# A change to a kernel

A Trainium2 kernel in Tile for eight cores. Each change is traced through the code before it is run; then its result is given, and at the end why.

## The inputs

From the reference program:

~~~python
kernel_name = 'mk_metaformer_d1_conv_nchw96_cbf418'
~~~

The reference program's inputs, by name, type and shape, before any split over the cores:

~~~text
x: bfloat16 [4, 96, 256, 256]
L0_conv_Wv: bfloat16 [96, 96]
L0_conv_bv: bfloat16 [96]
L0_conv_Wqk: bfloat16 [192, 96]
L0_conv_bqk: bfloat16 [192]
L0_conv_Wm1: bfloat16 [2, 256]
L0_conv_bm1: bfloat16 [256]
L0_conv_Wm2: bfloat16 [256, 3]
L0_conv_bm2: bfloat16 [3]
L0_conv_Wdw: bfloat16 [96, 1, 5, 5]
L0_conv_bdw: bfloat16 [96]
L0_conv_Wp: bfloat16 [96, 96]
L0_conv_bp: bfloat16 [96]
L0_ffn_W1: bfloat16 [384, 96]
L0_ffn_b1: bfloat16 [384]
L0_ffn_W2: bfloat16 [96, 384]
L0_ffn_b2: bfloat16 [96]
~~~

## The kernel

This version passes the check below.

~~~python
import numpy as np
import concourse.bass as bass
from concourse import mybir
from concourse.kernels.custom_comms.mesh import tile_mesh_allgather_device
from concourse.replica_groups import get_cc_xor_peer_info
BF = mybir.dt.bfloat16
F16 = mybir.dt.float16
F32 = mybir.dt.float32
I16 = mybir.dt.int16
I32 = mybir.dt.int32
ALU = mybir.AluOpType
ACT = mybir.ActivationFunctionType
AX = mybir.AxisListType
C = 96
HID = 384
NB = 16
T = 2048
SCALE = 32.0 ** -0.5
CHUNKS = [(s,) for s in range(16)]
EARLY = {"x", "sqa", "rb", "vc", "q", "k", "vt", "P", "am", "av", "ar", "at", "rf", "rbf", "Rb"}
BOUNDS = (float(np.exp(38.0)), float(np.exp(30.0)), 40.0)
MAGIC = 1.5 * 2.0 ** 31
def input_shard_spec():
    return {"x": (("core_a", "core_b"), None, None, None)}
def _consts():
    ident = np.eye(128, dtype=np.float32)
    d = -(np.arange(15) - 7).astype(np.float32)
    v = np.sign(d) * np.log1p(np.abs(d))
    rel = np.stack([np.repeat(v, 15), np.tile(v, 15)]).astype(np.float32)
    p = np.arange(128)
    my, mx, w2 = (p % 64) // 8, p % 8, p // 64
    n = np.arange(64)
    ny, nx = n // 8, n % 8
    same_c = ((mx[:, None] < 4) == (nx[None] < 4)) | (w2[:, None] == 0)
    same_r = (my[:, None] < 4) == (ny[None] < 4)
    sel = np.zeros((128, 16, 32), np.float32)
    for j in range(16):
        sel[p, j, 2 * j + w2] = 1.0
    flags = np.zeros((2, 128), np.float32)
    flags[1] = 1.0
    return ident, rel, same_c.astype(np.float32), (~same_r).astype(np.float32), sel, flags
def kernel(tc, ins, outs):
    nc = tc.nc
    out = outs[0]
    x = ins["x"]
    hh = nc.sync.partition_id() % 2
    hh = nc.sync.snap(hh)
    ident_c, rel_c, samec_c, diffr_c, sel_c, flags_c = _consts()
    d_ident = nc.inline_tensor(ident_c, name="c_ident")
    d_rel = nc.inline_tensor(rel_c, name="c_rel")
    d_samec = nc.inline_tensor(samec_c, name="c_samec")
    d_diffr = nc.inline_tensor(diffr_c, name="c_diffr")
    d_sel = nc.inline_tensor(sel_c.reshape(128, 512), name="c_sel")
    d_flags = nc.inline_tensor(flags_c, name="c_flags")
    from contextlib import ExitStack
    es = ExitStack()
    with es:
        cp = es.enter_context(tc.tile_pool(name="consts", bufs=1))
        pp = es.enter_context(tc.tile_pool(name="psum", bufs=1, space=bass.MemoryType.PSUM))
        dp = es.enter_context(tc.tile_pool(name="dram", bufs=1, space=bass.MemoryType.DRAM))
        def W(shape, dt, tag, bufs=1):
            return (pools.get("guarded") or (wpb if tag in EARLY else pools["late"])).tile(shape, dt, name=tag, tag=tag, bufs=bufs)
        def PS(tag=None, bufs=None, shape=(128, 512), dt=F32):
            n = int(np.prod(shape[1:]))
            v = pp.tile([128, 512 if dt == F32 else 1024], dt, name="bank", tag="bank", bufs=8)[:shape[0], :n]
            if len(shape) == 3:
                v = v.rearrange("p (a b) -> p a b", b=shape[2])
            return v
        ident = cp.tile([128, 128], BF, name="ident")
        idf16 = cp.tile([128, 128], F16, name="idf16")
        sel = cp.tile([128, 16, 32], BF, name="sel")
        flag = cp.tile([128, 1], F32, name="flag")
        nflag = cp.tile([128, 1], F32, name="nflag")
        ones = cp.tile([128, 1], BF, name="ones")
        pools = {}
        es2 = es.enter_context(ExitStack())
        wpb = es2.enter_context(tc.tile_pool(name="early", bufs=1))
        def load_rows(dst, i0, n):
            xi = x[0]
            if i0 + n <= 126:
                nc.sync.dma_start(dst, xi[:, bass.ds(hh * 128 + (2 + i0), n), :])
            elif i0 >= 126:
                nc.sync.dma_start(dst, xi[:, bass.ds(hh * (-128) + (128 + i0 - 126), n), :])
            else:
                k = 126 - i0
                load_rows(dst[:, 0:k], i0, k)
                load_rows(dst[:, k:n], 126, n - k)
        first_x = {}
        for s_ in range(2):
            first_x[s_] = W([C, T], BF, "x", 3)
            load_rows(first_x[s_][:].rearrange("c (r w) -> c r w", w=256), 2 + 8 * s_, 8)
        stage_pool = tc.tile_pool(name="stage", bufs=1)
        sp = stage_pool.__enter__()
        idst = sp.tile([128, 128], F32, name="idst")
        nc.sync.dma_start(idst[:], d_ident[:, :])
        nc.vector.tensor_copy(ident[:], idst[:])
        nc.vector.tensor_copy(idf16[:], idst[:])
        nc.vector.memset(ones[:], 1.0)
        nc.sync.dma_start(flag[:], d_flags[bass.ds(hh, 1), :].rearrange("a p -> p a"))
        nc.vector.tensor_scalar(nflag[:], flag[:], -1.0, 1.0, op0=ALU.mult, op1=ALU.add)
        gacc = cp.tile([128, NB, 6], F32, name="gacc")
        gmax = cp.tile([C, 64], F32, name="gmax")
        gval = cp.tile([128, 3], F32, name="gval")
        glim = cp.tile([128, 3], F32, name="glim")
        gbit = cp.tile([128, 3], BF, name="gbit")
        gmine = cp.tile([1, 16], F32, name="gmine")
        gall = cp.tile([1, 8, 16], F32, name="gall")
        gsum = cp.tile([1, 1], F32, name="gsum")
        gint = cp.tile([1, 1], I32, name="gint")
        nc.gpsimd.memset(gmax[:], 0.0)
        nc.gpsimd.memset(gval[:], 0.0)
        nc.gpsimd.memset(gmine[:], 0.0)
        for i, b in enumerate(BOUNDS):
            nc.gpsimd.memset(glim[:, i:i + 1], b)
        wT = {}
        for nm, key, bkey, r0 in (("q", "L0_conv_Wqk", "L0_conv_bqk", 0), ("k", "L0_conv_Wqk", "L0_conv_bqk", 96), ("v", "L0_conv_Wv", "L0_conv_bv", 0)):
            raw = sp.tile([C, C], BF, name="raw" + nm)
            nc.sync.dma_start(raw[:], ins[key][r0:r0 + C, :])
            s = sp.tile([C, 1], F32, name="rs" + nm)
            nc.vector.tensor_reduce(s[:], raw[:], AX.X, ALU.add)
            nc.vector.tensor_scalar(s[:], s[:], -1.0 / C, None, op0=ALU.mult)
            cen = sp.tile([C, C], F16, name="cen" + nm)
            nc.vector.tensor_scalar(cen[:], raw[:], s[:, 0:1], None, op0=ALU.add)
            ps = PS(shape=(C, C))
            nc.tensor.matmul(ps[:], cen[:], idf16[:C, :C], start=True, stop=True)
            w = cp.tile([128, C], F16, name="wT" + nm)
            nc.vector.memset(w[C:128, :], 0.0)
            nc.vector.tensor_copy(w[:C, :], ps[:])
            br = sp.tile([C + 1, C], BF, name="br" + nm)
            nc.sync.dma_start(br[C:C + 1, :], ins[bkey][r0:r0 + C].rearrange("(a o) -> a o", a=1))
            nc.vector.tensor_copy(w[C:C + 1, :], br[C:C + 1, :])
            wT[nm] = w
        rawp = sp.tile([C, C], BF, name="rawp")
        nc.sync.dma_start(rawp[:], ins["L0_conv_Wp"][:, :])
        ps = PS(shape=(C, C))
        nc.tensor.matmul(ps[:], rawp[:], ident[:C, :C], start=True, stop=True)
        wpT = cp.tile([128, C], BF, name="wpT")
        nc.vector.memset(wpT[C:128, :], 0.0)
        nc.vector.tensor_copy(wpT[:C, :], ps[:])
        bdw = sp.tile([C, 1], BF, name="bdw")
        nc.sync.dma_start(bdw[:], ins["L0_conv_bdw"][:].rearrange("(o a) -> o a", a=1))
        bpr = sp.tile([C, 1], BF, name="bpr")
        nc.sync.dma_start(bpr[:], ins["L0_conv_bp"][:].rearrange("(o a) -> o a", a=1))
        ps = PS(shape=(C, 1))
        nc.tensor.matmul(ps[:], wpT[:C, :], bdw[:], start=True, stop=True)
        cvec = cp.tile([C, 1], F32, name="cvec")
        nc.vector.tensor_tensor(cvec[:], ps[:], bpr[:], op=ALU.add)
        def q_mul_tile(dst_f16, src):
            nc.vector.tensor_copy(dst_f16, src)
            nc.vector.tensor_scalar(dst_f16.bitcast(I16), dst_f16.bitcast(I16), MAGIC, MAGIC, op0=ALU.add, op1=ALU.subtract)
        w1T = cp.tile([128, HID], F16, name="w1T")
        nc.vector.memset(w1T[C:128, :], 0.0)
        w2T = cp.tile([128, 3, C], F16, name="w2T")
        for i in range(3):
            r = sp.tile([128, C], BF, name="w1r%d" % i)
            nc.sync.dma_start(r[:], ins["L0_ffn_W1"][i * 128:(i + 1) * 128, :])
            rq = sp.tile([128, C], F16, name="w1q%d" % i)
            q_mul_tile(rq[:], r[:])
            ps = PS(shape=(C, 128), dt=F16)
            nc.tensor.transpose(ps[:], rq[:], idf16[:])
            nc.vector.tensor_copy(w1T[:C, i * 128:(i + 1) * 128], ps[:])
        r = sp.tile([C, HID], BF, name="w2r")
        nc.sync.dma_start(r[:], ins["L0_ffn_W2"][:, :])
        rq = sp.tile([C, HID], F16, name="w2q")
        q_mul_tile(rq[:], r[:])
        for i in range(3):
            ps = PS(shape=(128, C), dt=F16)
            nc.tensor.transpose(ps[:], rq[:, i * 128:(i + 1) * 128], idf16[:C, :C])
            nc.vector.tensor_copy(w2T[:, i, :], ps[:])
        b1 = cp.tile([128, 3], F32, name="b1")
        b2 = cp.tile([C, 1], F32, name="b2")
        b1r = sp.tile([128, 3], BF, name="b1r")
        nc.sync.dma_start(b1r[:], ins["L0_ffn_b1"][:].rearrange("(i p) -> p i", p=128))
        b1h = sp.tile([128, 4], F16, name="b1h")
        nc.vector.tensor_copy(b1h[:, 0:3], b1r[:])
        b2r = sp.tile([C, 1], BF, name="b2r")
        nc.sync.dma_start(b2r[:], ins["L0_ffn_b2"][:].rearrange("(p a) -> p a", a=1))
        nc.vector.tensor_copy(b1h[:C, 3:4], b2r[:])
        nc.vector.tensor_scalar(b1h[:, 0:3].bitcast(I16), b1h[:, 0:3].bitcast(I16), MAGIC, MAGIC, op0=ALU.add, op1=ALU.subtract)
        nc.vector.tensor_scalar(b1h[:C, 3:4].bitcast(I16), b1h[:C, 3:4].bitcast(I16), MAGIC, MAGIC, op0=ALU.add, op1=ALU.subtract)
        nc.vector.tensor_copy(b1[:], b1h[:, 0:3])
        nc.vector.tensor_copy(b2[:], b1h[:C, 3:4])
        relt = sp.tile([2, 225], F32, name="relt")
        nc.sync.dma_start(relt[:], d_rel[:, :])
        wm1r = sp.tile([2, 256], BF, name="wm1r")
        nc.sync.dma_start(wm1r[:], ins["L0_conv_Wm1"][:, :])
        wm1 = sp.tile([2, 256], F32, name="wm1")
        nc.vector.tensor_copy(wm1[:], wm1r[:])
        bm1r = sp.tile([128, 2], BF, name="bm1r")
        nc.sync.dma_start(bm1r[:], ins["L0_conv_bm1"][:].rearrange("(i p) -> p i", p=128))
        bm1 = sp.tile([128, 2], F32, name="bm1")
        nc.vector.tensor_copy(bm1[:], bm1r[:])
        wm2r = sp.tile([128, 2, 3], BF, name="wm2r")
        nc.sync.dma_start(wm2r[:], ins["L0_conv_Wm2"][:, :].rearrange("(i p) h -> p i h", p=128))
        wm2 = sp.tile([128, 2, 3], F16, name="wm2")
        nc.vector.tensor_copy(wm2[:], wm2r[:])
        bm2r = sp.tile([128, 3], BF, name="bm2r")
        nc.sync.dma_start(bm2r[:], ins["L0_conv_bm2"][:].partition_broadcast(128))
        hid = sp.tile([128, 2, 15, 15], F32, name="hid")
        for i in range(2):
            ps = PS(shape=(128, 225))
            nc.tensor.matmul(ps[:], wm1[:, i * 128:(i + 1) * 128], relt[:], start=True, stop=True)
            nc.scalar.activation(hid[:, i].rearrange("p a b -> p (a b)"), ps[:], ACT.Relu, bias=bm1[:, i:i + 1])
        h8 = sp.tile([128, 2, 2, 8, 15, 8], F16, name="h8")
        for b0 in range(8):
            nc.vector.tensor_copy(h8[:, 0, :, b0], hid[:, :, :, b0:b0 + 8])
            nc.vector.tensor_tensor(h8[:, 1, :, b0], hid[:, :, :, b0:b0 + 8], h8[:, 0, :, b0], op=ALU.subtract)
        mc = sp.tile([128, 64], F32, name="mc")
        mr_ = sp.tile([128, 64], F32, name="mr_")
        nc.sync.dma_start(mc[:], d_samec[:, :])
        nc.sync.dma_start(mr_[:], d_diffr[:, :])
        EB = cp.tile([128, 4, 3, 64], BF, name="EB")
        def bias_table():
            psb = PS(shape=(64, 64, 3))
            for n in range(64):
                ny, nx = n // 8, n % 8
                for i in range(4):
                    nc.tensor.matmul(psb[:, n, :], h8[:, i // 2, i % 2, 7 - nx, 7 - ny:15 - ny, :].rearrange("p a b -> p (a b)"), wm2[:, i % 2, :], start=(i == 0), stop=(i == 3))
            bsum = sp.tile([128, 64, 3], F32, name="bsum")
            nc.vector.tensor_tensor(bsum[:64], psb[:], bm2r[:64].unsqueeze(1).to_broadcast([64, 64, 3]), op=ALU.add)
            psb = PS(shape=(128, 64, 3))
            nc.tensor.matmul(psb[64:128].rearrange("p n h -> p (n h)"), idst[:64, :64], bsum[:64].rearrange("p n h -> p (n h)"), start=True, stop=True)
            nc.vector.tensor_copy(bsum[64:128], psb[64:128])
            bh = sp.tile([128, 3, 64], F32, name="bh")
            bt3 = sp.tile([128, 3, 64], F32, name="bt3")
            lbs = [sp.tile([128, 3, 64], F32, name="lb%d" % i) for i in range(3)]
            rowf = sp.tile([128, 64], F32, name="rowf")
            nc.vector.tensor_scalar(rowf[:], mr_[:], flag[:, 0:1], None, op0=ALU.mult)
            nc.vector.tensor_scalar(rowf[:], rowf[:], -1.0, 1.0, op0=ALU.mult, op1=ALU.add)
            nc.vector.tensor_copy(bh[:], bsum[:].rearrange("p n h -> p h n"))
            b3 = [128, 3, 64]
            nc.vector.tensor_reduce(gval[:, 2:3], bh[:].rearrange("p h n -> p (h n)"), AX.X, ALU.max)
            nc.gpsimd.dma_start(LBd[:, 0], bh[:])
            both = sp.tile([128, 64], F32, name="both")
            nc.vector.tensor_tensor(both[:], mc[:], rowf[:], op=ALU.mult)
            nc.scalar.activation(EB[:, 0].rearrange("p h n -> p (h n)"), bh[:].rearrange("p h n -> p (h n)"), ACT.Exp)
            for i, m_ in ((1, mc), (2, rowf), (3, both)):
                nc.vector.tensor_scalar(m_[:], m_[:], 100.0, -100.0, op0=ALU.mult, op1=ALU.add)
                bt3 = lbs[i - 1]
                nc.vector.tensor_tensor(bt3[:], bh[:], m_[:].unsqueeze(1).to_broadcast(b3), op=ALU.add)
                nc.gpsimd.dma_start(LBd[:, i], bt3[:])
                nc.scalar.activation(EB[:, i].rearrange("p h n -> p (h n)"), bt3[:].rearrange("p h n -> p (h n)"), ACT.Exp)
        sels = sp.tile([128, 16, 32], F32, name="sels")
        nc.sync.dma_start(sels[:].rearrange("p a b -> p (a b)"), d_sel[:, :])
        nc.vector.tensor_copy(sel[:], sels[:])
        wdr = sp.tile([C, 5, 5], BF, name="wdr")
        nc.sync.dma_start(wdr[:].rearrange("c a b -> c (a b)"), ins["L0_conv_Wdw"][:, 0, :, :].rearrange("c a b -> c (a b)"))
        Z = [dp.tile([C, 6, 20, 16, 2], BF, name="Zd%d" % i) for i in range(2)]
        def put_z(i, w):
            wi = sp.tile([C, 6, 20, 16, 2], BF, name="wi%d" % i)
            for pq in range(2):
                nc.vector.tensor_copy(wi[:, :, :, :, pq], w[:, pq:pq + 6])
            nc.sync.dma_start(Z[i][:].rearrange("c d r s q -> c (d r s q)"), wi[:].rearrange("c d r s q -> c (d r s q)"))
        wz = sp.tile([C, 7, 20, 16], BF, name="wz")
        wf = wz[:].rearrange("c d r s -> c d (r s)")
        nc.vector.memset(wz[:], 0.0)
        for dx in range(5):
            for dy in range(5):
                d = 5 - dx
                o = 16 * dy
                nc.vector.tensor_copy(wf[:, d, o:o + 15 * 17 + 1:17], wdr[:, dy, dx:dx + 1].to_broadcast([C, 16]))
        put_z(0, wz)
        CW = cp.tile([128, 3, 32, 128], BF, name="CWt")
        def load_cw(zt, r0, r1, g0=0, g1=32):
            for c_ in range(3):
                for par in range(2):
                    p0 = c_ * 40 + par
                    for t in range(3):
                        d = 3 - 2 * (t - 1) - par
                        m0 = c_ * 32
                        src = zt[:, d, r0:r1].rearrange("(g c) r s q -> c r g (s q)", c=3)[c_]
                        nc.sync.dma_start(CW[p0 + 2 * r0:p0 + 2 * r1 - 1:2, t, g0:g1, m0:m0 + 32], src[:, g0:g1])
        def late_taps():
            wl = sp.tile([C, 7, 20, 16], BF, name="wl")
            nc.vector.tensor_copy(wl[:].rearrange("c d r s -> c (d r s)"), wz[:].rearrange("c d r s -> c (d r s)"))
            for (r, s) in ((14, 10), (14, 11), (15, 11), (12, 12), (13, 12), (13, 13)):
                nc.vector.tensor_scalar(wl[:, :, r, s], wl[:, :, r, s], nflag[:C, 0:1], None, op0=ALU.mult)
            wfl = sp.tile([C, 5, 5], F32, name="wfl")
            nc.vector.tensor_scalar(wfl[:], wdr[:], flag[:C, 0:1], None, op0=ALU.mult)
            for (r, s, dy) in ((12, 10, 4), (11, 11, 4), (12, 11, 3), (15, 12, 1), (16, 12, 0), (15, 13, 0)):
                for dx in range(5):
                    d = 5 - dx
                    nc.vector.tensor_tensor(wl[:, d, r, s:s + 1], wl[:, d, r, s:s + 1], wfl[:, dy, dx:dx + 1], op=ALU.add)
            put_z(1, wl)
            stage_pool.__exit__(None, None, None)
            pools["late"] = es2.enter_context(tc.tile_pool(name="late", bufs=1, reuse_waits="tile"))
        LBd = dp.tile([128, 4, 3, 64], F32, name="LBd")
        Vd = dp.tile([C, 132, 2, 130], BF, name="Vd")
        CVd = [dp.tile([C, 16, 2, 128], BF, name="CVd%d" % u) for u in range(8)]
        r1d = [dp.tile([16, 128], F16, name="r1d%d" % s) for s in range(17)]
        r2d = [dp.tile([16, 128], F16, name="r2d%d" % s) for s in range(16)]
        Rd = [dp.tile([C, 64], BF, name="Rd%d" % s) for s in range(16)]
        every = [nc.dram_tensor("every%d" % c, [8, C, len(bs) * T], BF) for c, bs in enumerate(CHUNKS)]
        mhalf = cp.tile([128, 16], F32, name="mhalf")
        nc.vector.memset(mhalf[:], -0.5)
        xs_t = [cp.tile([128, T], F16, name="xs%d" % i) for i in range(2)]
        ao_t = [cp.tile([128, 8, 256], BF, name="ao%d" % i) for i in range(5)]
        cv_t = [cp.tile([128, 8, 2, 128], BF, name="cv%d" % i) for i in range(2)]
        xe = sp.tile([128, 1024], F16, name="xe")
        tt_t = [cp.tile([128, T], F16, name="tt%d" % i) for i in range(2)]
        ci_t = cp.tile([128, 32, 130], BF, name="ci")
        for t_ in xs_t + [xe]:
            nc.gpsimd.memset(t_[C:128, :].bitcast(F32), 0.0)
            nc.gpsimd.memset(t_[C:C + 1, :], 1.0)
        def clear_pads():
            nc.gpsimd.memset(CW[:].rearrange("p a b c -> p (a b c)").bitcast(F32), 0.0)
            nc.gpsimd.memset(ci_t[96:128].rearrange("p a b -> p (a b)").bitcast(F32), 0.0)
            for t_ in ao_t:
                nc.gpsimd.memset(t_[C:128].rearrange("p a b -> p (a b)").bitcast(F32), 0.0)
            for t_ in cv_t:
                nc.gpsimd.memset(t_[C:128].rearrange("p a b c -> p (a b c)").bitcast(F32), 0.0)
            for t_ in tt_t:
                nc.gpsimd.memset(t_[C:128, :].bitcast(F32), 0.0)
        cen = cp.tile([C, C], F16, name="cen")
        nc.vector.tensor_scalar(cen[:], idf16[:C, :C], 1.0 / C, None, op0=ALU.subtract)
        def evac(e, o, i):
            if e == "v":
                nc.vector.tensor_copy(o, i)
            else:
                nc.scalar.activation(o, i, ACT.Copy)
        class Stats:
            def __init__(self, xt, sq, nch, eps, dtile, tag):
                self.__dict__.update(xt=xt, sq=sq, nch=nch, eps=eps, dt=dtile, tag=tag)
            def mm(self):
                self.st = st = PS(shape=(128, 2, self.nch))
                for c in range(self.nch):
                    sl = slice(c * 128, (c + 1) * 128)
                    nc.tensor.matmul(st[:, 0, c:c + 1], self.xt[:, sl], ones[:C, :], start=True, stop=True)
                    nc.tensor.matmul(st[:, 1, c:c + 1], self.sq[:, sl], ones[:C, :], start=True, stop=True)
            def small(self):
                nch, tag, st = self.nch, self.tag, self.st
                m = W([128, 16], F32, tag + "m", 2)
                v = W([128, 16], F32, tag + "v", 2)
                self.rr = rr = W([128, 32], F16, tag + "r", 2)
                nc.vector.tensor_scalar(m[:, :nch], st[:, 0, :], 1.0 / C, None, op0=ALU.mult)
                nc.vector.tensor_tensor(v[:, :nch], m[:, :nch], m[:, :nch], op=ALU.mult)
                nc.vector.scalar_tensor_tensor(v[:, :nch], st[:, 1, :], 1.0 / C, v[:, :nch], op0=ALU.mult, op1=ALU.subtract)
                nc.vector.tensor_scalar(v[:, :nch], v[:, :nch], 0.0, self.eps, op0=ALU.max, op1=ALU.add)
                nc.gpsimd.tensor_tensor(rr[:, :nch], v[:, :nch], mhalf[:, :nch], op=ALU.pow)
            def fin(self):
                k = self.nch
                tp = PS(shape=(32, 128), dt=F16)
                nc.tensor.transpose(tp[:k, :], self.rr[:, :k], idf16[:])
                ts = W([32, 128], F16, self.tag + "t", 2)
                nc.vector.tensor_copy(ts[:k, :], tp[:k, :])
                nc.sync.dma_start(self.dt[0:k, :], ts[:k, :])
        def vtile():
            vc = W([C, 2216], BF, "vc", 1)
            def view(o):
                return vc[:, o:o + 2080].rearrange("c (r q i) -> c r q i", q=2, i=130)
            return vc, view
        def v_store(vc, view, n, dst_rows):
            nc.gpsimd.tensor_copy(view(0)[:, :n, :, 1:3], view(129)[:, :n, :, 0:2])
            v = view(0)
            nc.gpsimd.tensor_copy(v[:, :n, 0, 0:1], v[:, :n, 0, 2:3])
            nc.gpsimd.tensor_copy(v[:, :n, 1, 0:1], v[:, :n, 1, 1:2])
            nc.gpsimd.tensor_copy(v[:, :n, 0, 129:130], v[:, :n, 0, 128:129])
            nc.gpsimd.tensor_copy(v[:, :n, 1, 129:130], v[:, :n, 1, 127:128])
            for (i0, k0, m) in dst_rows:
                nc.gpsimd.dma_start(Vd[:, i0:i0 + m].rearrange("c r q i -> c (r q i)"), vc[:, k0 * 260:(k0 + m) * 260])
        class Ln1:
            def __init__(self, loads, nrows, dtile, xs):
                self.n = nrows * 256
                self.dt, self.xs, self.nrows = dtile, xs, nrows
                if "guarded" not in pools and loads[0][1] - 2 in (0, 8):
                    self.xt = first_x[(loads[0][1] - 2) // 8]
                    return
                self.xt = W([C, T], BF, "x", 3)
                xv = self.xt[:, :self.n].rearrange("c (r w) -> c r w", w=256)
                for (k, i0, m) in loads:
                    load_rows(xv[:, k:k + m], i0, m)
            def square(self):
                sq = W([C, T], BF, "sqa", 1)
                nc.gpsimd.tensor_tensor(sq[:, :self.n], self.xt[:, :self.n], self.xt[:, :self.n], op=ALU.mult)
                self.st = Stats(self.xt, sq, self.n // 128, 1e-6, self.dt, "a")
            def fin(self):
                self.st.fin()
                self.rb = rb = W([C, T], F16, "rb", 1) if self.nrows == 8 else sp.tile([C, 1024], F16, name="rbe")
                nch = self.n // 128
                nc.sync.dma_start(rb[:, :self.n], self.dt[0:nch, :].rearrange("a b -> (a b)").partition_broadcast(C))
            def apply(self):
                n = self.n
                x3 = self.xt[:, :n].rearrange("c (r w) -> c r w", w=256)
                r3 = self.rb[:, :n].rearrange("c (r w) -> c r w", w=256)
                o3 = self.xs[:C, :n].rearrange("c (w r x) -> c r w x", w=32, x=8)
                def win(a):
                    return a[:, :, 4:252].rearrange("c r (w x) -> c r w x", x=8)
                nc.vector.tensor_tensor(o3[:, :, 0:31, :], win(x3), win(r3), op=ALU.mult)
                nc.vector.tensor_tensor(o3[:, :, 31, 0:4], x3[:, :, 252:256], r3[:, :, 252:256], op=ALU.mult)
                nc.vector.tensor_tensor(o3[:, :, 31, 4:8], x3[:, :, 0:4], r3[:, :, 0:4], op=ALU.mult)
        class Edge(Ln1):
            def __init__(self):
                Ln1.__init__(self, ((0, 0, 2), (2, 130, 2)), 4, r1d[16], xe)
            def v(self):
                vc, view = vtile()
                for k in range(2):
                    ps = PS(shape=(C, 512))
                    nc.tensor.matmul(ps[:].rearrange("c (r w x) -> c r w x", r=2, x=8), wT["v"][:], self.xs[:, 0:1024].rearrange("c (w r x) -> c r w x", w=32, x=8)[:, 2 * k:2 * k + 2], start=True, stop=True)
                    evac("a", view(3)[:, 2 * k:2 * k + 2, :, 0:128].rearrange("c r q i -> c r i q"), ps[:].rearrange("c (r i q) -> c r i q", r=2, q=2))
                v_store(vc, view, 4, ((0, 0, 2), (130, 2, 2)))
        class Band(Ln1):
            def __init__(self, s):
                self.s = s
                self.qkt = [None, None]
                Ln1.__init__(self, ((0, 2 + 8 * s, 8),), 8, r1d[s], xs_t[s % 2])
            def qk(self, hf):
                qk = self.qkt[hf] = {}
                for nm in ("q", "k"):
                    t_ = W([C, 1024], BF, nm, 2)
                    for e in range(2):
                        ps = PS(shape=(C, 512))
                        nc.tensor.matmul(ps[:], wT[nm][:], self.xs[:, hf * 1024 + e * 512:hf * 1024 + (e + 1) * 512], start=True, stop=True)
                        evac("a", t_[:, e * 512:(e + 1) * 512], ps[:])
                        yield
                    qk[nm] = t_
            def vpoly(self):
                xw = self.xs[:].rearrange("c (w r x) -> c r w x", w=32, x=8)
                vc, view = vtile()
                for k in range(4):
                    ps = PS(shape=(C, 512))
                    nc.tensor.matmul(ps[:].rearrange("c (r w x) -> c r w x", r=2, x=8), wT["v"][:], xw[:, 2 * k:2 * k + 2], start=True, stop=True)
                    evac("a", view(3)[:, 2 * k:2 * k + 2, :, 0:128].rearrange("c r q i -> c r i q"), ps[:].rearrange("c (r i q) -> c r i q", r=2, q=2))
                    yield
                v_store(vc, view, 8, ((2 + 8 * self.s, 0, 8),))
            def vtok(self):
                self.vt = vt = W([128, 16, C], BF, "vt", 2)
                for j0 in range(0, 16, 5):
                    nj = min(5, 16 - j0)
                    ps = PS(shape=(128, 5, C))
                    for j in range(nj):
                        nc.tensor.matmul(ps[:, j, :], self.xs[:, (j0 + j) * 128:(j0 + j + 1) * 128], wT["v"][:], start=True, stop=True)
                    evac("v", vt[:, j0:j0 + nj, :], ps[:, :nj, :])
                    yield
            def scores(self, hf):
                if hf == 0:
                    self.P = W([128, 3, 16, 64], BF, "P", 2)
                P, qk = self.P, self.qkt[hf]
                sps = [PS("s", 3, shape=(128, 8, 64)) for _ in range(3)]
                for j in range(8):
                    if j == 4:
                        yield
                    for w2 in range(2):
                        c0 = (2 * j + w2) * 64
                        for h in range(3):
                            nc.tensor.matmul(sps[h][w2 * 64:(w2 + 1) * 64, j, :], qk["k"][32 * h:32 * h + 32, c0:c0 + 64],
                                             qk["q"][32 * h:32 * h + 32, c0:c0 + 64], start=True, stop=True)
                for h in range(3):
                    nc.scalar.activation(P[:, h, hf * 8:hf * 8 + 8, :], sps[h][:], ACT.Exp, scale=SCALE, accum_out=gacc[:, self.s, hf * 3 + h:hf * 3 + h + 1])
                    e0 = 2 if self.s == NB - 1 else 0
                    nj = 8 if hf == 0 else 7
                    p1 = P[:, h, hf * 8:hf * 8 + nj, :]
                    nc.vector.tensor_tensor(p1, p1, EB[:, e0, h, :].unsqueeze(1).to_broadcast([128, nj, 64]), op=ALU.mult)
                    if hf == 1:
                        p2 = P[:, h, 15, :]
                        nc.vector.tensor_tensor(p2, p2, EB[:, e0 + 1, h, :], op=ALU.mult)
                yield
            def sums(self):
                P, s = self.P, self.s
                Rp = PS("pv", 2, shape=(C, 64))
                for j in range(16):
                    for h in range(3):
                        nc.tensor.matmul(Rp[32 * h:32 * h + 32, :], sel[:, j, :], P[:, h, j, :], start=(j == 0), stop=(j == 15), tile_position=(0, 32 * h))
                rf = W([C, 64], F32, "rf", 2)
                nc.vector.reciprocal(rf[:], Rp[:])
                nc.vector.tensor_tensor(gmax[:], gmax[:], rf[:], op=ALU.max)
                rbf = W([C, 64], BF, "rbf", 2)
                nc.vector.tensor_copy(rbf[:], rf[:])
                nc.sync.dma_start(Rd[s][:, :], rbf[:])
                self.Rb = Rb = W([C, 32, 64], BF, "Rb", 2)
                nc.sync.dma_start(Rb[:].rearrange("p a b -> p (a b)"), Rd[s][:, :].rearrange("(h w) n -> h (w n)", h=3).unsqueeze(1).to_broadcast([3, 32, T]))
            def guarded_scores(self, hf):
                if hf == 0:
                    self.P = W([128, 3, 16, 64], BF, "P", 2)
                    self.Rb = W([C, 32, 64], BF, "Rb", 2)
                    nc.gpsimd.memset(self.Rb[:], 1.0)
                P, qk = self.P, self.qkt[hf]
                e0 = 2 if self.s == NB - 1 else 0
                for h in range(3):
                    ps = PS(shape=(128, 8, 64))
                    for j in range(8):
                        for w2 in range(2):
                            c0 = (2 * j + w2) * 64
                            nc.tensor.matmul(ps[w2 * 64:(w2 + 1) * 64, j, :], qk["q"][32 * h:32 * h + 32, c0:c0 + 64],
                                             qk["k"][32 * h:32 * h + 32, c0:c0 + 64], start=True, stop=True)
                    t_ = W([128, 8, 64], F32, "gt", 2)
                    for (j0, j1, e) in ((0, 8, e0),) if hf == 0 else ((0, 7, e0), (7, 8, e0 + 1)):
                        nc.vector.scalar_tensor_tensor(t_[:, j0:j1], ps[:, j0:j1], SCALE, lbt[:, e, h, :].unsqueeze(1).to_broadcast([128, j1 - j0, 64]), op0=ALU.mult, op1=ALU.add)
                    mx = W([128, 8], F32, "gm", 2)
                    nc.vector.tensor_reduce(mx[:], t_[:], AX.X, ALU.max)
                    nc.vector.tensor_tensor(t_[:], t_[:], mx[:].unsqueeze(2).to_broadcast([128, 8, 64]), op=ALU.subtract)
                    nc.scalar.activation(t_[:], t_[:], ACT.Exp)
                    sm = W([128, 8], F32, "gs", 2)
                    nc.vector.tensor_reduce(sm[:], t_[:], AX.X, ALU.add)
                    nc.vector.reciprocal(sm[:], sm[:])
                    p_ = W([128, 8, 64], BF, "gp", 2)
                    nc.vector.tensor_tensor(p_[:], t_[:], sm[:].unsqueeze(2).to_broadcast([128, 8, 64]), op=ALU.mult)
                    ps = PS(shape=(128, 8, 64))
                    for j in range(8):
                        for w2 in range(2):
                            b = slice(w2 * 64, (w2 + 1) * 64)
                            nc.tensor.matmul(ps[b, j, :], p_[b, j, :], ident[b, b], start=True, stop=True, tile_position=(w2 * 64, w2 * 64))
                    evac("a", P[:, h, hf * 8:hf * 8 + 8, :], ps[:])
            def pv(self, hf):
                P, vt, Rb = self.P, self.vt, self.Rb
                self.ao = ao_t[self.s % 5]
                ao = self.ao[:C]
                for _ in range(1):
                    u = [PS("pv", 2, shape=(C, 8, 64)) for _ in range(2)]
                    for j in range(8):
                        if j == 4:
                            yield
                        jj = hf * 8 + j
                        for w2 in range(2):
                            for h in range(3):
                                nc.tensor.matmul(u[w2][32 * h:32 * h + 32, j, :], vt[w2 * 64:(w2 + 1) * 64, jj, 32 * h:32 * h + 32],
                                                 P[w2 * 64:(w2 + 1) * 64, h, jj, :], start=True, stop=True, tile_position=(w2 * 64, 32 * h))
                    yield
                    for w2 in range(2):
                        x0 = hf * 128 + w2 * 8 + 4
                        nj = 7 if (hf == 1 and w2 == 1) else 8
                        rb = Rb[:].rearrange("c (a t) n -> c a t n", t=2)[:, hf * 8:hf * 8 + 8, w2, :]
                        uu = u[w2][:]
                        uv = uu.rearrange("c j (r x) -> c j r x", x=8)
                        rv = rb.rearrange("c j (r x) -> c j r x", x=8)
                        ap0 = ao[:, :, x0:x0 + 8]
                        oap = bass.AP(ap0.tensor, ap0.offset, [list(ap0.ap[0]), [16, nj], list(ap0.ap[1]), list(ap0.ap[2])])
                        nc.vector.tensor_tensor(oap, uv[:, 0:nj], rv[:, 0:nj], op=ALU.mult)
                        if nj == 7:
                            u7 = uu[:, 7, :].rearrange("c (r x) -> c r x", x=8)
                            r7 = rb[:, 7, :].rearrange("c (r x) -> c r x", x=8)
                            nc.vector.tensor_tensor(ao[:, :, 252:256], u7[:, :, 0:4], r7[:, :, 0:4], op=ALU.mult)
                            nc.vector.tensor_tensor(ao[:, :, 0:4], u7[:, :, 4:8], r7[:, :, 4:8], op=ALU.mult)
            def proj_load(self):
                s = self.s
                self.cv = cv_t[self.s % 2]
                cv = self.cv[:C]
                u, r0 = s // 2, (s % 2) * 8
                nc.sync.dma_start(cv.rearrange("c r q i -> c (r q i)"), CVd[u][:, r0:r0 + 8].rearrange("c r q i -> c (r q i)"))
            def res_load(self):
                s = self.s
                self.xr = xr = W([C, T], BF, "xr", 2)
                load_rows(xr[:].rearrange("c (r w) -> c r w", w=256), 2 + 8 * s, 8)
            def proj(self):
                ao, cv, xr = self.ao, self.cv, self.xr
                self.x1 = x1 = W([C, T], F16, "x1", 4)
                for k in range(4):
                    ps = PS(shape=(C, 512))
                    nc.tensor.matmul(ps[:], wpT[:], ao[:, 2 * k:2 * k + 2, :].rearrange("c r w -> c (r w)"), start=True, stop=False)
                    nc.tensor.matmul(ps[:].rearrange("c (r i q) -> c r i q", r=2, q=2), wpT[:], cv[:, 2 * k:2 * k + 2].rearrange("c r q i -> c r i q"), start=False, stop=True)
                    sl = slice(k * 512, (k + 1) * 512)
                    nc.vector.scalar_tensor_tensor(x1[:, sl], ps[:], cvec[:, 0:1], xr[:, sl], op0=ALU.add, op1=ALU.add)
                    yield
                sq = W([C, T], BF, "sqb", 2)
                nc.gpsimd.tensor_tensor(sq[:], x1[:], x1[:], op=ALU.mult)
                self.st2 = Stats(x1, sq, 16, 1e-5, r2d[self.s], "b")
            def fin2(self):
                self.st2.fin()
                self.rm = rm = W([C, T], F16, "rm", 2)
                nc.sync.dma_start(rm[:], r2d[self.s][:, :].rearrange("a b -> (a b)").partition_broadcast(C))
            def ln2(self):
                x1, rm = self.x1, self.rm
                self.tt = tt_t[self.s % 2]
                tt = self.tt[:C]
                for k in range(4):
                    sl = slice(k * 512, (k + 1) * 512)
                    ps = PS(shape=(C, 512))
                    nc.tensor.matmul(ps[:], cen[:], x1[:, sl], start=True, stop=True)
                    nc.vector.tensor_tensor(tt[:, sl], ps[:], rm[:, sl], op=ALU.mult)
                    yield
                nc.vector.tensor_scalar(tt.bitcast(I16), tt.bitcast(I16), MAGIC, MAGIC, op0=ALU.add, op1=ALU.subtract)
                self.y = [None, None]
            def ffn1(self, k):
                self.y[k] = y = W([128, 3, 1024], F16, "y", 2)
                for i in range(3):
                    for e in range(2):
                        sl = slice(k * 1024 + e * 512, k * 1024 + (e + 1) * 512)
                        ps = PS(shape=(128, 512))
                        nc.tensor.matmul(ps[:], w1T[:, i * 128:(i + 1) * 128], self.tt[:, sl], start=True, stop=True)
                        evac("a", y[:, i, e * 512:(e + 1) * 512], ps[:])
                        yield
                    nc.vector.tensor_scalar(y[:, i], y[:, i], b1[:, i:i + 1], 0.0, op0=ALU.add, op1=ALU.max)
                    nc.vector.tensor_scalar(y[:, i].bitcast(I16), y[:, i].bitcast(I16), MAGIC, MAGIC, op0=ALU.add, op1=ALU.subtract)
            def ffn2(self, k):
                if k == 0:
                    self.z = W([C, T], F16, "z", 1)
                y, z, x1 = self.y[k], self.z, self.x1
                for e in range(2):
                    ps = PS(shape=(C, 512))
                    for i in range(3):
                        nc.tensor.matmul(ps[:], w2T[:, i, :], y[:, i, e * 512:(e + 1) * 512], start=(i == 0), stop=(i == 2))
                    evac("a", z[:, k * 1024 + e * 512:k * 1024 + (e + 1) * 512], ps[:])
                    yield
                if k == 1:
                    nc.vector.tensor_scalar(z[:], z[:], b2[:, 0:1], None, op0=ALU.add)
                    ob = x1[:].bitcast(BF)
                    nc.gpsimd.tensor_tensor(ob, x1[:], z[:], op=ALU.add)
                    if "guarded" in pools:
                        nc.sync.dma_start(again[:, self.s * T:(self.s + 1) * T], ob)
                    else:
                        nc.gpsimd.dma_start(out[0, :, 4 + 8 * self.s:12 + 8 * self.s, :].rearrange("c r w -> c (r w)"), ob)
        cvs = {}
        def conv_load(u):
            for c_ in range(3):
                src = Vd[:, 16 * u:16 * u + 20].rearrange("(g c) r q i -> c (r q) g i", c=3)[c_]
                nc.sync.dma_start(ci_t[c_ * 40:c_ * 40 + 40, :, :], src)
        def conv(u, g0, g1):
            if g0 == 0:
                cvs[u] = W([C, 32, 128], BF, "co", 1)
            co = cvs[u]
            for g4 in range(g0, g1):
                ps = PS(shape=(128, 4, 128))
                for gg in range(4):
                    g = g4 * 4 + gg
                    for t in range(3):
                        nc.tensor.matmul(ps[:, gg, :], CW[:, t, g, :], ci_t[:, g, t:t + 128], start=(t == 0), stop=(t == 2))
                    if gg == 1:
                        yield
                evac("a", co[:, g4 * 4:g4 * 4 + 4, :], ps[:C])
                yield
            if g1 == 8:
                for c_ in range(3):
                    dst = CVd[u][:].rearrange("(g c) r q i -> c (r q) g i", c=3)[c_]
                    nc.sync.dma_start(dst, co[c_ * 32:c_ * 32 + 32, :, :])
        bands = {}
        def B(s):
            return bands.get(s)
        def run(*gens):
            gens = [g for g in gens if g is not None]
            while gens:
                for g in list(gens):
                    try:
                        next(g)
                    except StopIteration:
                        gens.remove(g)
        def proj_step(p):
            return 16 if p in (12, 13) else 17 if p > 13 else p + 4
        def ffn_step(p):
            return proj_step(p) + 1
        def conv_parts(t):
            if t == 16:
                return [(7, 0, 8)]
            u, odd = (t - 2) // 2, t % 2
            return [(u, 4 * odd, 4 * odd + 4)] if 0 <= u < 7 else []
        def step(t):
            b0, b1_, b2_ = B(t), B(t + 1), B(t + 2)
            bps = [bands[p] for p in range(NB) if proj_step(p) == t]
            bfs = [bands[p] for p in range(NB) if ffn_step(p) == t]
            more, bfs = bfs[1:], bfs[:1]
            nbs = [bands[p] for p in range(NB) if proj_step(p) == t + 1]
            pieces = [(u, g, g + 1) for (u, g0, g1) in conv_parts(t) for g in range(g0, g1)]
            per = len(pieces) // 4
            def cv(k):
                return seq(*[conv(*a) for a in pieces[per * k:per * (k + 1)]])
            def seq(*gens):
                for g in gens:
                    if g is not None:
                        yield from g
            def of(b, f, *a):
                return getattr(b, f)(*a) if b else None
            def each(bs, f, *a):
                return seq(*[getattr(b, f)(*a) for b in bs])
            if 0 <= t + 3 < NB and not B(t + 3):
                bands[t + 3] = Band(t + 3)
            if b2_:
                b2_.st.mm()
                b2_.st.small()
            run(of(b1_, "qk", 0), cv(0))
            hook(t, 0)
            run(of(b1_, "vpoly"), each(bps, "proj"))
            for b in nbs:
                b.res_load()
            if b2_:
                b2_.fin()
            run(of(b1_, "scores", 0), each(bfs, "ln2"))
            hook(t, 1)
            run(of(b1_, "qk", 1), of(b1_, "vtok"), cv(1))
            run(each(bfs, "ffn1", 0), seq(cv(2), cv(3)))
            if t % 2 and 0 <= t - 1 <= 14:
                conv_load((t - 1) // 2)
            if t in (14, 15):
                load_cw(Z[1], 11, 17, 16 * (t % 2), 16 * (t % 2) + 16)
            for b in bps:
                b.st2.mm()
            hook(t, 2)
            run(of(b1_, "scores", 1), of(b0, "pv", 0))
            for b in bps:
                b.st2.small()
            run(each(bfs, "ffn1", 1), of(b0, "pv", 1))
            if b2_:
                b2_.apply()
            if B(t + 3):
                B(t + 3).square()
            hook(t, 3)
            run(each(bfs, "ffn2", 0))
            for b in nbs:
                b.proj_load()
            if b1_:
                b1_.sums()
            run(each(bfs, "ffn2", 1))
            for b in more:
                run(b.ln2())
                run(b.ffn1(0))
                run(b.ffn1(1))
                run(b.ffn2(0))
                run(b.ffn2(1))
            for b in bps:
                b.fin2()
        def store(c, r):
            n, r0 = len(CHUNKS[c]) * 8, 132 * (r % 2) + 4 * (1 - r % 2) + 8 * CHUNKS[c][0]
            m = min(n, 256 - r0)
            for (a, k0, k1) in ((r0, 0, m), (0, m, n)):
                if k1 > k0:
                    nc.gpsimd.dma_start(out[r // 2, :, a:a + k1 - k0, :].rearrange("c r w -> c (r w)"), every[c][r][:, k0 * 256:k1 * 256])
        entered = []
        def comm(sends, recvs, piece):
            if not sends and not recvs:
                return
            for arm in tc.SwitchCoreId([mybir.EngineType.Pool], n=128):
                r = arm.logical % 8
                if r == 0:
                    if not entered:
                        cc.wait_entry_barrier(synchronizes=[every[0][:, :, :]])
                    for c in recvs:
                        if piece == 0:
                            cc.wait_inc(cc.sems[c], 80, acquire=[every[c][:, :, :]])
                        for r_ in range(2 * piece, 2 * piece + 2):
                            if r_:
                                store(c, r_)
                for c in sends:
                    if r:
                        p = get_cc_xor_peer_info(arm.logical, r)
                        cc.remote_dma(every[c][r], bands[c].x1[:].bitcast(BF), remote_sem=cc.sems[c], pid=p.peer_pid,
                                      routing_id=p.peer_routing_id, dma_engine_mask=p.peer_dma_mask)
            entered.append(1)
        def hook(t, piece):
            sends = [p for p in range(NB) if ffn_step(p) + 1 == t] if piece == 0 else []
            recvs = [p for p in range(NB) if ffn_step(p) + 2 == t]
            comm(sends, recvs, piece)
        def flag_send():
            nc.vector.tensor_reduce(gval[:, 0:1], gacc[:].rearrange("p a b -> p (a b)"), AX.X, ALU.max)
            nc.vector.tensor_reduce(gval[:C, 1:2], gmax[:], AX.X, ALU.max)
            nc.vector.tensor_tensor(gbit[:], gval[:], glim[:], op=ALU.is_gt)
            ps = PS(shape=(1, 3))
            nc.tensor.matmul(ps[:], ones[:], gbit[:], start=True, stop=True)
            nc.vector.tensor_copy(gmine[:, 0:3], ps[:])
            cc.remote_dma_broadcast_einops(gall[:], gmine[:], remote_sem=cc.sems[16], repeat="R p f -> S p R f")
        def flag_read():
            cc.wait_inc(cc.sems[16], 16, acquire=[gall[:]])
            nc.vector.tensor_reduce(gsum[:], gall[:].rearrange("p a b -> p (a b)"), AX.X, ALU.add)
            nc.vector.tensor_copy(gint[:], gsum[:])
            return nc.values_load(gint[:, :], min_val=0, max_val=128 * 3 * 8, skip_runtime_bounds_check_because="a count of at most 128 * 3 * 8 flags")
        with tc.collective(replica_groups=[list(range(8))], sems=len(CHUNKS) + 1, shared_outs=[e[:, :, :] for e in every] + [gall[:]]) as cc:
            with tc.manual_schedule(engines={mybir.EngineType.PE, mybir.EngineType.Activation, mybir.EngineType.DVE, mybir.EngineType.Pool, mybir.EngineType.SP}):
                for t in range(-3, NB + 3):
                    step(t)
                    if t == 15:
                        flag_send()
                    if t == -3:
                        bands[1] = Band(1)
                    if t == -2:
                        bias_table()
                        ed = Edge()
                        clear_pads()
                        load_cw(Z[0], 0, 20)
                        ed.square()
                    if t == -1:
                        ed.st.mm()
                        ed.st.small()
                        ed.fin()
                    if t == 0:
                        ed.apply()
                        ed.v()
                        late_taps()
                unsafe = flag_read()
                for t in (NB + 3, NB + 4):
                    for k in range(4):
                        hook(t, k)
        es2.close()
        again = dp.tile([C, NB * T], BF, name="again")
        again_all = dp.tile([8, C, NB * T], BF, name="again_all")
        with tc.If(unsafe != 0):
            with tc.tile_pool(name="guarded", bufs=1) as gpool:
                pools["guarded"] = gpool
                lbt = gpool.tile([128, 4, 3, 64], F32, name="lbt")
                for w2 in range(2):
                    for i in range(4):
                        for h in range(3):
                            nc.sync.dma_start(lbt[w2 * 64:(w2 + 1) * 64, i, h, :], LBd[w2 * 64:(w2 + 1) * 64, i, h, :].rearrange("m n -> n m"))
                for s_ in range(NB):
                    b = Band(s_)
                    b.square()
                    b.st.mm()
                    b.st.small()
                    b.fin()
                    b.apply()
                    run(b.vtok())
                    for hf in range(2):
                        run(b.qk(hf))
                        b.guarded_scores(hf)
                        run(b.pv(hf))
                    b.proj_load()
                    b.res_load()
                    run(b.proj())
                    b.st2.mm()
                    b.st2.small()
                    b.fin2()
                    run(b.ln2())
                    for k in range(2):
                        run(b.ffn1(k))
                        run(b.ffn2(k))
                tile_mesh_allgather_device(tc, again_all[:], again[:], replica_groups=[list(range(8))])
                for r in range(8):
                    r0 = 4 + 128 * (r % 2)
                    m = min(128, 256 - r0)
                    for (a, k0, k1) in ((r0, 0, m), (0, m, 128)):
                        if k1 > k0:
                            nc.sync.dma_start(out[r // 2, :, a:a + k1 - k0, :].rearrange("c r w -> c (r w)"), again_all[r][:, k0 * 256:k1 * 256])
~~~

## The check

Each version is built for the chip and then run in the instruction-level simulator with its race detector on. The run must end, and the outputs must be finite and agree with the reference within bounds. A version can fail by a data race, a semaphore race, a deadlock, NaN or inf, wrong values, a read of memory that it has not written, or a refusal by the build. The simulator fills memory that was never written with NaN and refuses most reads of bytes that still belong to an earlier tile. Tile gives a tile its slot at its first write; tiles of one tag take their slots in the order in which the code first writes them, while other ready work may be reordered; a deadlock over slots is found when the kernel is built.

## Change 1, to the kernel above

~~~diff
--- before.py
+++ after.py
@@ -633,12 +633,12 @@
                     except StopIteration:
                         gens.remove(g)
         def proj_step(p):
-            return 16 if p in (12, 13) else 17 if p > 13 else p + 4
+            return 15 if p == 12 else 16 if p > 12 else p + 4
         def ffn_step(p):
-            return proj_step(p) + 1
+            return 17 if p > 12 else proj_step(p) + 1
         def conv_parts(t):
-            if t == 16:
-                return [(7, 0, 8)]
+            if t >= 14:
+                return [(t - 8, 0, 8)] if t < 16 else []
             u, odd = (t - 2) // 2, t % 2
             return [(u, 4 * odd, 4 * odd + 4)] if 0 <= u < 7 else []
         def step(t):
@@ -675,10 +675,11 @@
             hook(t, 1)
             run(of(b1_, "qk", 1), of(b1_, "vtok"), cv(1))
             run(each(bfs, "ffn1", 0), seq(cv(2), cv(3)))
-            if t % 2 and 0 <= t - 1 <= 14:
+            if t % 2 and 0 <= t - 1 <= 13:
                 conv_load((t - 1) // 2)
-            if t in (14, 15):
-                load_cw(Z[1], 11, 17, 16 * (t % 2), 16 * (t % 2) + 16)
+            if t == 14:
+                conv_load(7)
+                load_cw(Z[1], 11, 17)
             for b in bps:
                 b.st2.mm()
             hook(t, 2)
@@ -705,6 +706,53 @@
                 run(b.ffn2(1))
             for b in bps:
                 b.fin2()
+        def last_steps():
+            b11, b12, b13, b14, b15 = [bands[p] for p in range(11, 16)]
+            def stats(b):
+                b.st2.mm()
+                b.st2.small()
+            def parts(c, *ks):
+                for k in ks:
+                    comm([], [c], k)
+            comm([10], [], 0)
+            run(b11.ln2(), b13.proj())
+            b15.res_load()
+            b15.proj_load()
+            run(b11.ffn1(0), b14.proj())
+            parts(9, 0, 1)
+            stats(b13)
+            run(b11.ffn1(1))
+            b13.fin2()
+            stats(b14)
+            run(b11.ffn2(0), b12.ln2())
+            b14.fin2()
+            parts(9, 2, 3)
+            run(b11.ffn2(1), b12.ffn1(0))
+            comm([11], [], 0)
+            run(b12.ffn1(1), b13.ln2())
+            parts(10, 0, 1)
+            run(b12.ffn2(0), b13.ffn1(0), b15.proj())
+            stats(b15)
+            run(b12.ffn2(1))
+            b15.fin2()
+            comm([12], [], 0)
+            parts(10, 2, 3)
+            run(b13.ffn1(1), b14.ln2())
+            parts(11, 0, 1)
+            run(b13.ffn2(0), b14.ffn1(0))
+            run(b13.ffn2(1))
+            comm([13], [], 0)
+            parts(11, 2, 3)
+            run(b14.ffn1(1), b15.ln2())
+            parts(12, 0, 1)
+            run(b14.ffn2(0), b15.ffn1(0))
+            run(b14.ffn2(1))
+            comm([14], [], 0)
+            parts(12, 2, 3)
+            run(b15.ffn1(1))
+            run(b15.ffn2(0))
+            run(b15.ffn2(1))
+            comm([15], [], 0)
         def store(c, r):
             n, r0 = len(CHUNKS[c]) * 8, 132 * (r % 2) + 4 * (1 - r % 2) + 8 * CHUNKS[c][0]
             m = min(n, 256 - r0)
@@ -751,7 +799,7 @@
             return nc.values_load(gint[:, :], min_val=0, max_val=128 * 3 * 8, skip_runtime_bounds_check_because="a count of at most 128 * 3 * 8 flags")
         with tc.collective(replica_groups=[list(range(8))], sems=len(CHUNKS) + 1, shared_outs=[e[:, :, :] for e in every] + [gall[:]]) as cc:
             with tc.manual_schedule(engines={mybir.EngineType.PE, mybir.EngineType.Activation, mybir.EngineType.DVE, mybir.EngineType.Pool, mybir.EngineType.SP}):
-                for t in range(-3, NB + 3):
+                for t in range(-3, NB):
                     step(t)
                     if t == 15:
                         flag_send()
@@ -771,10 +819,11 @@
                         ed.apply()
                         ed.v()
                         late_taps()
+                last_steps()
                 unsafe = flag_read()
-                for t in (NB + 3, NB + 4):
+                for c in (13, 14, 15):
                     for k in range(4):
-                        hook(t, k)
+                        comm([], [c], k)
         es2.close()
         again = dp.tile([C, NB * T], BF, name="again")
         again_all = dp.tile([8, C, NB * T], BF, name="again_all")
~~~

### Trace

1. The diff, hunk by hunk.
 - `proj_step`/`ffn_step`: band 12 projects at 15 and bands 13, 14, 15 at 16; 13..15 get ffn step 17. This moves `bps`, `bfs`, `nbs`, sends and recvs, and so the tags "xr" (2), "x1" (4) and the buffers `cv_t` (2).
 - `conv_parts`: t=14 gives (6,0,8) and t=15 gives (7,0,8).
 - Loads: `conv_load` at odd t stops before u=7; at t=14 come `conv_load(7)` and `load_cw(Z[1], 11, 17)` (buffers `ci_t`, `CW`).
 - `last_steps`: hand-ordered tail for bands 11..15, with tags "xr", "x1", "y" (2), "z" (1), `tt_t` and semaphores `cc.sems[c]`.
 - Main loop ends at t=15, then `last_steps()`, `flag_read()`, and receives of 13, 14, 15.

2. Step functions by value. Band 0: proj 4, ffn 5. Band 10: 14, 15. Band 11: 15, 16. Band 12: 15, 16. Bands 13, 14, 15: 16, 17. At t=15, `bps`=[11,12], `bfs`=[10] and `more`=[]. `hook(15,0)` sends p with ffn step 14, which is 9; recvs have ffn step 13, which is 8. The tail sends 10..15, and receives 9..12 in `last_steps` and 13..15 after `flag_read`. Each chunk is sent once and gets pieces 0..3 once, so the count of 80 is awaited once per chunk. Sends and receives close.

3. Conv. Does conv(6) have its input at t=14? `conv_load(6)` runs at t=13 and reads Vd rows 96..115. Band 14 writes rows 114..121 in its `vpoly` at t=13, earlier in that step. At t=14 `pieces` has 8 entries and `per`=2, so cv(0)..cv(3) cover all of them, the last being conv(6,7,8), whose `g1 == 8` stores CVd[6]. Only then come `conv_load(7)` and `load_cw`. Rows 112..131 need band 15 (rows 122..129, `vpoly` at t=14) and the edge rows 130, 131, stored at t=0. Both precede, and conv(7) reads at t=15. This place closes.

4. Loads at t=14. `nbs` there are the bands with proj step 15: 11 and 12. `res_load` takes two "xr" tiles. The slot of band 10 was last read by `each(bps, "proj")` earlier in step 14, so both fit. `proj_load` puts 11 in `cv_t[1]` and 12 in `cv_t[0]`; band 12 reads CVd[6], stored in the same step before it. No fault.

5. Loads at t=15. The line is `nbs = [bands[p] for p in range(NB) if proj_step(p) == t + 1]`. With t + 1 = 16 and `16 if p > 12`, `nbs` = [13, 14, 15]: three bands. The passing code had two at each of t=15 (12, 13) and t=16 (14, 15). Question: do three `res_load` calls fit in `W([C, T], BF, "xr", 2)`? Bands 11 and 12 finished with their tiles in `proj` earlier in step 15, so both slots are free. Band 13 takes one and band 14 the other. Band 15's first write needs the slot of band 13. Its last reader is the `scalar_tensor_tensor(... xr[:, sl] ...)` in `b13.proj()`, which is issued only in `last_steps`.

6. Can `b13.proj()` run while that load waits? It reads `self.cv`, the `[:C]` rows included, in its second matmul. Those bytes are filled by `proj_load`, an `nc.sync.dma_start`, called later in step 15: `for b in nbs: b.proj_load()` after `hook(t, 3)`. The `load_rows` of band 15's "xr" is also an `nc.sync.dma_start`, and stands before it. SP is among the engines of `tc.manual_schedule(engines={... SP})`, so SP is taken to keep written order. The chain is:
 - SP: band 15 "xr" load waits for the release of band 13's tile.
 - That release waits for DVE in `b13.proj()`.
 - DVE waits for the PE matmuls on `cv_t[1]`.
 - Those wait for `proj_load` on SP, behind the blocked load.
The ring is closed; the DMA cannot start until its own successor has run. Since `tc.manual_schedule` lists SP, the later SP DMAs do not slip past.

7. Does anything break the ring? `b15.res_load()` and `b15.proj_load()` in `last_steps` come after `run(b11.ln2(), b13.proj())`, which is the right place for band 15, but `step(15)` has already loaded band 15 too. Nothing guards `nbs` against p=15. The second call only makes a fourth "xr" tile; it does not remove the third. The ring holds.

8. If SP were free to hoist the `proj_load` calls: `self.cv = cv_t[self.s % 2]` gives band 13 `cv_t[1]`, band 14 `cv_t[0]`, band 15 `cv_t[1]`. Band 15's load in step 15 then overwrites band 13's conv rows before `b13.proj()` reads them. Band 13 would be projected with CVd[7] rows 8..15 instead of CVd[6] rows 8..15: finite and wrong. So reordering does not lead to a pass; it gives F instead.

9. Tail tags. "x1" has 4: band 13 needs band 9's slot (sent at t=15), band 14 needs 10 (`comm([10], [], 0)` first), band 15 needs 11 (sent before its proj). This closes. "y" has 2: in `run(b12.ffn2(0), b13.ffn1(0), b15.proj())` the first ACT write of band 13's y needs band 12's y[0], still to be read by the e=1 matmuls of `b12.ffn2(0)`. Those are on PE, ahead of band 13's second `ffn1` matmul. They do not read what that ACT copy produces, and PE needs only a bank of the eight. No ring is seen there, only a stall.

10. Weighing. Steps 5 and 6 come first and do not depend on timing: three live "xr" tiles on two slots, with the third load ahead of the SP loads that band 13's release needs. The overwritten `cv_t[1]` of step 8 is certain too, but lies behind that point. Only looser SP order would turn the result into wrong values. The forecast is a slot deadlock, expected already when the kernel is built.

Verdict before the run: it deadlocks (chance of passing: 3 in 100).

### Result

The version deadlocked.

~~~text
concourse.bass_interp.DeadlockException: Deadlock detected!
Tile xr_12062 (needed by I-12063, InstDMACopy from kernel.py::81) is waiting for a slot of tag 'xr' (without tag= or offset=, a tile's tag is its name) of pool 'late' (bufs=2); all of that tag's slots are held by xr_12058, xr_12060.
If the tiles on a line above must be live at the same time, raise bufs= for their tag or give some of them another tag.
Core 0, ins I-12064, InstDMACopy from kernel.py::83 deadlocked waiting for instruction I-12063, InstDMACopy from kernel.py::81 to start in instruction I-12064
Core 0, ins I-12220, InstDMACopy from kernel.py::623 deadlocked waiting for instruction I-12064, InstDMACopy from kernel.py::83 to start in instruction I-12220
Core 0, ins I-12221, InstDMACopy from kernel.py::623 deadlocked waiting for instruction I-12220, InstDMACopy from kernel.py::623 to start in instruction I-12221
Core 0, ins I-12222, InstDMACopy from kernel.py::623 deadlocked waiting for instruction I-12221, InstDMACopy from kernel.py::623 to start in instruction I-12222
Core 0, ins I-12513, InstDMACopy from kernel.py::538 deadlocked waiting for instruction I-12222, InstDMACopy from kernel.py::623 to start in instruction I-12513
Core 0, ins I-12514, InstDMACopy from kernel.py::538 deadlocked waiting for instruction I-12221, InstDMACopy from kernel.py::623 to complete in instruction I-12514
Core 0, ins I-12514, InstDMACopy from kernel.py::538 deadlocked waiting for instruction I-12513, InstDMACopy from kernel.py::538 to start in instruction I-12514
Core 0, ins I-12515, InstDMACopy from kernel.py::538 deadlocked waiting for instruction I-12221
~~~

## Trying a fix

Steps 5 and 6 found this. xr_12058 and xr_12060 are bands 13 and 14, xr_12062 band 15; behind I-12063 stand the conv stores I-12220 to I-12222 and `proj_load` I-12513. `last_steps` already loads band 15 correctly, so step 15 must skip it. The message is cut.

~~~diff
--- before.py
+++ after.py
@@ -647,5 +647,5 @@
             bfs = [bands[p] for p in range(NB) if ffn_step(p) == t]
             more, bfs = bfs[1:], bfs[:1]
-            nbs = [bands[p] for p in range(NB) if proj_step(p) == t + 1]
+            nbs = [bands[p] for p in range(NB - 1) if proj_step(p) == t + 1]
             pieces = [(u, g, g + 1) for (u, g0, g1) in conv_parts(t) for g in range(g0, g1)]
             per = len(pieces) // 4
~~~

Step 15 then loads two "xr" tiles, bands 13 and 14, and `cv_t[1]` keeps band 13's rows until its projection. Band 15 loads once, after `b13.proj()`. No space is added. Counting "x1", "rm", "sqb" and "z" through `last_steps` shows each slot freed in time. The remaining risk is "y": its first write in `b13.ffn1(0)` waits for later PE matmuls of `b12.ffn2(0)`, a stall without a ring by the listing. Chance of passing: 85 in 100.

The patched version passed the check.

The run confirms that dropping band 15 from `nbs` clears the deadlock and that the rest of the tail passes; the patched version was not run on a chip. The patch cures the fault. It gives up only the early loads of band 15 in step 15, which `last_steps` repeated anyway; every projection step and the hand-ordered tail stay. The printed code shows no other place to mend.

## Why change 1 failed

The rule is that the tiles of a tag live at once may not exceed its `bufs` when the reader that frees a slot, or something that this reader needs, stands behind the blocked load on a queue kept in written order. Here the reader is on DVE, and what it needs is band 13's `proj_load` on SP. It comes from the code and the message. Before the change no step prefetched more than two bands, and their `proj()` ran early in the next step, ahead of that step's `res_load` calls. The build stops while ordering instructions, so no program exists.

The trace in hindsight. The forecast was right, and steps 5 and 6 decided it. The printed chain settles step 6's assumption that SP keeps written order.

Step 9's finding of a stall without a ring agrees with the pass of the patched version. The overwrite of `cv_t[1]` in step 8 is gone from the patched version, since band 15 leaves `nbs`; its wrong values were never run.

To carry over. When a schedule change moves more items into one step, count the tiles each prefetch loop then allocates against that tag's `bufs`, and see whether the reader that frees a slot, or a load that this reader needs, stands behind the blocked load on an in-order queue.
